# A change to a kernel

A Trainium2 kernel in raw Bass. Each change is traced through the code before it is run; then its result is given, and at the end why.

## The inputs

From the reference program:

~~~python
kernel_name = 'mk_macaron_d2_jaxref_r4_3aaf96'
~~~

The reference program's inputs, by name, type and shape:

~~~text
L0_attn_x: float32 [8, 512, 256]
L0_attn_Wq: float32 [256, 256]
L0_attn_Wk: float32 [256, 256]
L0_attn_Wv: float32 [512, 256]
L0_attn_Wg: float32 [512, 256]
L0_attn_Wgk1: float32 [32, 256]
L0_attn_Wgk2: float32 [256, 32]
L0_attn_bgk2: float32 [256]
L0_attn_Wout: float32 [256, 512]
L0_attn_rms_w: float32 [128]
L0_ffn_w12: float32 [8, 512, 256]
L0_ffn_w3: float32 [8, 256, 256]
L0_ffn_shared_w1: float32 [1024, 256]
L0_ffn_shared_w2: float32 [1024, 256]
L0_ffn_shared_w3: float32 [256, 1024]
L0_ffn_router_w: float32 [8, 256]
L0_ffn_expert_bias: float32 [8]
L1_attn_w_qkv: float32 [768, 256]
L1_attn_b_qkv: float32 [768]
L1_attn_w_out: float32 [256, 256]
L1_attn_b_out: float32 [256]
L1_ffn_W1: float32 [1024, 256]
L1_ffn_b1: float32 [1024]
L1_ffn_W2: float32 [256, 1024]
L1_ffn_b2: float32 [256]
~~~

## The kernel

This version passes the check below. Parts that the changes do not touch are left out, as marked.

~~~python
from contextlib import ExitStack
import concourse.bass as bass
from concourse import mybir
P = 128
D = 256
KT = D // P
NSEQ, SEQ = 8, 512
TPS = SEQ // P
EPS = 1e-5
WS = 64.0
HS = 16.0
NE, HE = 8, 256
HSH = 1024
SU, EU = HSH // P, HE // P
TOPK = 2
REGION = NSEQ * SEQ + P
TILES = NSEQ * SEQ * TOPK // P + NE - 1
TILES += -TILES % 4
DUMP = TILES - NSEQ * SEQ * TOPK // P
ROWS = NE * REGION + DUMP * P
FF = 1024
FU = FF // P
PRODS = 4
RELUS = 4
H, DK, DV = 4, 64, 128
GPAIR = H // 2
LOW = 32
GATE_NORM = 32.0
AH, AD = 16, 16
PAD = 16
QB, KB = 32, 64
NB = SEQ // QB
BPT = P // QB
HG = AH // 4
VF = NB // 2 + 1
VF_FIRST = 5
MASKED = -1e30
ALU = mybir.AluOpType
ACT = mybir.ActivationFunctionType
AX = mybir.AxisListType
# ... lines 41 to 43 left out
LATER = {"w_up": KT * NE * 2 * HE, "w_dn": NE * EU * D, "g_qk": KT * 2 * H * DK, "g_v": KT * H * DV,
         "g_g": KT * H * DV, "g_k1": KT * LOW, "g_k2": H * DK, "a_o": KT * D}
LPS = 2
LCH = sum(LATER.values()) // (NSEQ * LPS)
# ... lines 48 to 50 left out
SUBLAYERS = ("ffn0", "gla", "ffn0", "l1ffn", "win", "l1ffn")
CONST_COLS = {"ident": 128, "ones": 128, "causal": 128, "cumref": 128, "after": 128, "ends": 2, "tri": NE * NE,
              "window": 64, "edge": 2, "heads": 8, "iota": TILES, "regions": NE}
def const_at(name):
    at = 0
    for n, w in CONST_COLS.items():
        if n == name:
            return slice(at, at + w)
        at += w
NCONST = sum(CONST_COLS.values())
def ds(at, n):
    return bass.ds(at, n)
def build(nc, T, out):
    ctx = ExitStack()
    with ctx:
        def sb(name, shape, dt=F32):
            return ctx.enter_context(nc.sbuf_tensor(name, shape, dt))
        def sem(name):
            return ctx.enter_context(nc.semaphore(name))
# ... lines 70 to 73 left out
        def const(name):
            return consts[:, const_at(name)]
        ident = const("ident")
        def pair(name, cols, rows=P):
            return sb(name + "_hi", [rows, cols], F16), sb(name + "_lo", [rows, cols], F16)
# ... lines 79 to 85 left out
        def later_at(name, rows=P):
            at = 0
            for n, w in LATER.items():
                if n == name:
                    return later[0][0:rows, at:at + w], later[1][0:rows, at:at + w]
                at += w
# ... lines 92 to 114 left out
        XW = SEQ + 2 * PAD
        xt_hi = sb("xt_hi", [P, 2, KT, XW], F16)
        xt_lo = sb("xt_lo", [P, 2, KT, XW], F16)
        TOK = slice(PAD, PAD + SEQ)
        WORK = 44416
        work = sb("work", [P, WORK // 4])
        class Carve:
            def __init__(self, base=None):
                self.base = work if base is None else base
                self.room = (4 if base is None else 2) * self.base.shape[1]
                self.at = 0
# ... lines 126 to 141 left out
        ps = ctx.enter_context(nc.psum_tensor("ps", [P, 8, 512], F32))
# ... lines 143 to 146 left out
        NST = 4
# ... lines 148 to 160 left out
        def names(prefix, text):
            return {n: sem(f"{prefix}_{n}") for n in text.split()}
        S = []
        for n, kind in enumerate(SUBLAYERS):
            text = {
# ... lines 166 to 171 left out
                "gla": "t_ready t_hi t_lo qk_ready qk_copied logits_ready lb_ready soft_step g_ready v_ready v_copied "
                       "kt_ready cum_ready exps_ready q_ready k_ready kdec_ready at_ready masked st_ready s_step "
                       "gate_ready gate_done o_ready sq_ready ss_ready orstd_step orstd_ready og_ready ogt_ready "
                       "ogt_hi ogt_lo y_ready y_taken",
# ... lines 176 to 184 left out
        def earlier(n):
            return SUBLAYERS[:n].count("ffn0")
        SPLIT = [("w_sh1", wsh1, KT * HSH), ("w_sh2", wsh2, KT * HSH), ("w_r", wr, KT * NE), ("w_sh3", wsh3, SU * D),
                 ("g_o", go, H * D), ("a_qkv", aqkv, KT * 3 * D)]
        FIRST = 4
        CH = 2048
        TERN = [("w_1", w1q), ("w_2", w2q)]
# ... lines 192 to 194 left out
        def load_of(m):
            return m if m < FIRST else m + len(TERN)
        def load_done(eng, m):
            eng.wait_ge(staged[m % NST], 16 * (m // NST + 1))
        def staging_left(eng):
            eng.wait_ge(w_lo_done, len(SPLIT))
            eng.wait_ge(tern, 10)
        def ffn0_space():
# ... lines 203 to 210 left out
            m.silu, m.prod = r([2, SEQ]), r([PRODS, SEQ])
            m.scores, m.biased, m.mask, m.rank, m.row = (r([TPS, NE]) for _ in range(5))
            m.beats, m.ties = r([TPS, NE, NE]), r([TPS, NE, NE])
            m.onehot, m.picked = r([TOPK, TPS * NE]), r([TOPK, TPS * NE])
# ... lines 215 to 223 left out
        def later_stage(m):
            return yg[:, :, :].rearrange("p t d -> p (t d)")[:, 0:LCH], m.tile_x.rearrange("p v d -> p (v d)")[:, 0:LCH]
        def yg_buffers(n):
            if "ffn0" in SUBLAYERS[n:]:
                return [yg[:, :, :]]
            at = Carve(wup[0])
            return [at([TPS, D]), at([TPS, D])]
        def is_last(g):
            return isinstance(g, int) and g == NSEQ - 1
        def after_ffn0(n):
            return n > 0 and SUBLAYERS[n - 1] == "ffn0"
        def l1ffn_space():
            r = Carve()
            return r([2, FU, SEQ], F16), r([2, FU, SEQ], F16), r([RELUS, SEQ])
# ... lines 238 to 274 left out
        STORE_LAG = 6
        expert_x = nc.dram_tensor("expert_x", (ROWS, D + 1), F32, kind="Internal").ap()
        expert_y = nc.dram_tensor("expert_y", (TILES * P, D), F32, kind="Internal").ap()
        GB = (3, 4, 5, 6)
        QKB = (0, 1, 2, 7)
        SB = (2, 7, 0, 1)
        block = ctx.enter_context(nc.Block())
        def each_sequence(eng, body, peel=False):
            with eng.Fori(0, NSEQ // 2 - peel) as i:
                for u in range(2):
                    body(2 * i + u, u)
            if peel:
                for u in range(2):
                    body(NSEQ - 2 + u, u)
        def each_tile(eng, step, depth):
            def has_of(i):
                return lambda back: 0 <= i - back < TILES
            first = 8
            for i in range(first):
                step(i, i // 4, i % 4, has_of(i))
            with eng.Fori(first // 4, TILES // 4) as b:
                for u in range(4):
                    step(4 * b + u, b, u, lambda back: True)
            for i in range(TILES, TILES + depth):
                step(i, i // 4, i % 4, has_of(i))
        def skewed(eng, step):
            step(0, 0, True, False)
            with eng.Fori(0, NSEQ // 2 - 1) as i:
                step(2 * i + 1, 1, True, True)
                step(2 * i + 2, 0, True, True)
            step(NSEQ - 1, 1, True, True)
            step(NSEQ, 0, False, True)
# ... lines 307 to 340 left out
                def step(i, b, u, has):
                    if has(0):
                        row = sp.value_load(m.table[0:1, ds(i, 1)], min_val=0, max_val=ROWS - P)
                        if not isinstance(i, int) or i >= 4:
                            sp.wait_ge(s["tile_prod"], i - 3 + T0)
                        sp.dma_start(m.tile_x[:, u, :], expert_x[ds(row, P), :]).then_inc(s[f"tile_in{u}"], 16)
                    if has(STORE_LAG):
                        j, v = i - STORE_LAG, (u - STORE_LAG) % 4
                        sp.wait_ge(s["tile_y"], j + 1 + T0)
                        sp.dma_start(expert_y[ds(j * P, P), :], m.t_y[:, v, :]).then_inc(s[f"tile_out{v}"], 16)
# ... lines 351 to 365 left out
            def rstd_of(m):
                pool.wait_ge(mv_ready, m + 1)
                nc.gpsimd.tensor_tensor(rstd[:], mv[:, :, 1], eps[:], ALU.add).then_inc(rstd_step, 1)
                pool.wait_ge(rstd_step, m + 3)
                nc.gpsimd.tensor_tensor(rstd[:], rstd[:], neghalf[:, 0:TPS], ALU.pow).then_inc(rstd_ready, 1)
            def work_left(n):
                if n:
                    pool.wait_ge(x_updated, N0(n))
                else:
                    staging_left(pool)
# ... lines 376 to 390 left out
            def gathers(n):
                for v in range(4):
                    pool.wait_ge(S[n - 1][f"tile_out{v}"], 4 * TILES * (1 + earlier(n - 1)))
                gather(n - 1, 0, 0, yg_buffers(n))
                rstd_of(N0(n))
                gather(n - 1, 1, 1, yg_buffers(n))
            def more_gathers(n, g, u):
                if after_ffn0(n) and not (isinstance(g, int) and g >= NSEQ - 2):
                    gather(n - 1, g + 2, u, yg_buffers(n))
            def l1ffn(n):
                s = S[n]
                def body(g, u):
                    pool.wait_ge(xn_ready, g + N0(n) + 1)
                    for t in range(TPS):
                        ins = nc.gpsimd.tensor_tensor(x[:, ds(g * TPS + t, 1), :], x[:, ds(g * TPS + t, 1), :],
                                                      b2_row[:, None, :], ALU.add)
                    ins.then_inc(s["bias_added"], 1)
                    rstd_of(g + N0(n) + 1)
                    more_gathers(n, g, u)
                each_sequence(pool, body, after_ffn0(n))
# ... lines 411 to 432 left out
            def gla(n):
                s, m = S[n], gla_space()
                work_left(n)
                nc.gpsimd.memset(m.qz, 0.0).then_inc(s["q_ready"], 2)
                def body(g, u):
                    rstd_of(g + N0(n) + 1)
                    more_gathers(n, g, u)
                    pool.wait_ge(s["ss_ready"], g * TPS + TPS)
                    nc.gpsimd.tensor_tensor(m.orstd, m.ss, eps[:, None, :].broadcast_to([P, TPS, H]), ALU.add).then_inc(s["orstd_step"], 1)
                    pool.wait_ge(s["orstd_step"], g + 1)
                    nc.gpsimd.tensor_tensor(m.orstd, m.orstd, neghalf.rearrange("p (a b) -> p a b", b=H), ALU.pow).then_inc(s["orstd_ready"], 1)
                each_sequence(pool, body, after_ffn0(n))
# ... lines 445 to 483 left out
            def halves_hi(which):
                for m in which:
                    name, dst, n = SPLIT[m]
                    load_done(act, load_of(m))
                    nc.scalar.activation(dst[0][:, 0:n], stage[:, load_of(m) % NST, 0:n], ACT.Copy,
                                         scale=rms_col if name == "g_o" else WS).then_inc(w_hi_done, 1)
            def later_hi(m, g, v):
                act.wait_ge(later_in[v], 16 * (g + 1))
                nc.scalar.activation(later[0][:, ds((g * LPS + v) * LCH, LCH)], later_stage(m)[v], ACT.Copy,
                                     scale=WS).then_inc(later_hi_done, 1)
            def xt_hi_of(m, u):
                act.wait_ge(pt_ready, m + 1)
                nc.scalar.activation(xt_hi[:, u, :, TOK], ps[:, 0:KT, :], ACT.Copy).then_inc(xt_hi_ready, 1)
# ... lines 497 to 500 left out
                    def hi(k):
                        act.wait_ge(s["prod_ready"], (g + G0) * SU + k + 3)
                        if k == 0:
                            act.wait_ge(s["y_ready"], (g + G0) * 2 + 2)
                        nc.scalar.activation(m.h_hi[:, k, :], m.prod[:, k % PRODS, :], ACT.Copy).then_inc(s["h_hi_ready"], 1)
# ... lines 506 to 548 left out
                    def hi(k):
                        act.wait_ge(s["relu_ready"], g * FU + k + 1)
                        if k == 0:
                            act.wait_ge(s["y_ready"], g * 2 + 2)
                        nc.scalar.activation(h_hi[:, u, k, :], relu[:, k % RELUS, :], ACT.Copy).then_inc(s["h_hi_ready"], 1)
# ... lines 554 to 567 left out
                def low_queries_keys(g, first=False):
                    act.wait_ge(s["t_ready"], g + 1)
                    nc.scalar.activation(m.t_hi[0:LOW], ps[0:LOW, 2, :], ACT.Copy, scale=1 / WS).then_inc(s["t_hi"], 1)
                    for j in range(2 * GPAIR):
                        act.wait_ge(s["qk_ready"], g * 2 * GPAIR + j + 1)
                        if j == GPAIR and not first:
                            act.wait_ge(s["ss_ready"], g * TPS)
                        dst, p = (m.q, j) if j < GPAIR else (m.k, j - GPAIR)
                        nc.scalar.activation(dst[:, p], ps[:, QKB[j], :], ACT.Copy,
                                             scale=(DK ** -0.5 if j < GPAIR else 1.0) / WS).then_inc(s["qk_copied"], 1)
# ... lines 578 to 613 left out
                def queries_keys(g):
                    for j in range(2 * KT):
                        act.wait_ge(s["qk_ready"], g * 2 * KT + j + 1)
                        f = j % KT
                        dst, b = (m.q[:, f], bq_col) if j < KT else (m.k[:, f, TOK], bk_col)
                        nc.scalar.activation(dst, ps[:, 2 + j, :], ACT.Identity, bias=b[:, f:f + 1],
                                             scale=1 / WS).then_inc(s["qk_copied"], 1)
# ... lines 621 to 638 left out
                def ct_hi(s, m, g, t):
                    act.wait_ge(s["ct_ready"], g * TPS + t + 3)
                    nc.scalar.activation(m.c_hi[:, :, t * P:(t + 1) * P], ps[:, 1, 0:KT * P].rearrange("p (f q) -> p f q", f=KT),
                                         ACT.Copy).then_inc(s["ct_hi"], 1)
# ... lines 643 to 655 left out
        def _(dve):
            def halves_lo(which):
                for m in which:
                    name, dst, n = SPLIT[m]
                    dve.wait_ge(w_hi_done, m + 1)
                    nc.vector.scalar_tensor_tensor(out=dst[1][:, 0:n], in0=stage[:, load_of(m) % NST, 0:n],
                                                   scalar=rms_col if name == "g_o" else WS, in1=dst[0][:, 0:n],
                                                   op0=ALU.mult, op1=ALU.subtract).then_inc(w_lo_done, 1)
            def later_lo(m, g, v):
                at = ds((g * LPS + v) * LCH, LCH)
                dve.wait_ge(later_hi_done, g * LPS + v + 1)
                nc.vector.scalar_tensor_tensor(out=later[1][:, at], in0=later_stage(m)[v], scalar=WS, in1=later[0][:, at],
                                               op0=ALU.mult, op1=ALU.subtract).then_inc(later_lo_done, 1)
# ... lines 669 to 686 left out
            def ln_stats(m, at):
                for t in range(TPS):
                    ins = nc.vector.bn_stats(stats[:, t, :], x[:, ds(at + t, 1), :].rearrange("p a d -> p (a d)"))
                ins.then_inc(ln_step, 1)
                dve.wait_ge(ln_step, m + 1)
                dve.sem_inc(stood, 1)
                for t in range(TPS):
                    ins = nc.vector.bn_aggr(mv[:, t, :], stats[:, t, :])
                ins.then_inc(mv_ready, 1)
            def ln_scale(m, at, first=False):
                dve.wait_ge(mv_ready, m + 1)
                dve.wait_ge(rstd_ready, m + 1)
                if not first:
                    dve.wait_ge(pt_ready, m)
                for t in range(TPS):
                    ins = nc.vector.tensor_scalar(xn[:, t, 0:D], x[:, ds(at + t, 1), :].rearrange("p a d -> p (a d)"),
                                                  mv[:, t, 0:1], rstd[:, t:t + 1], ALU.subtract, ALU.mult)
                ins.then_inc(xn_ready, 1)
            def xt_lo_of(m, u):
                dve.wait_ge(xt_hi_ready, m + 1)
                nc.vector.tensor_tensor(xt_lo[:, u, :, TOK], ps[:, 0:KT, :], xt_hi[:, u, :, TOK], ALU.subtract).then_inc(xt_lo_ready, 1)
            def next_at(g):
                return ((g + 1) % NSEQ) * TPS
            def integer_rows(n, q, u):
                nc.vector.tensor_scalar(gather_rows[:, u], expert_rows[:, :, ds(q * TPS, TPS)], 0.0, None,
                                        ALU.add).then_inc(S[n]["rows_step"], 1)
            def combine(n, q, u):
                s, G0 = S[n], earlier(n) * NSEQ
                dve.wait_ge(s["gathered0"], 16 * TPS * (q + 1 + G0))
                dve.wait_ge(s["gathered1"], 16 * TPS * (q + 1 + G0))
                integer_rows(n, q + 2, u)
                b = yg_buffers(n + 1)
                xs = x[:, ds(q * TPS, TPS), :]
                nc.vector.tensor_tensor(xs, xs, b[u % len(b)], ALU.add).then_inc(s["combined"], 1)
                dve.wait_ge(s["combined"], q + 1 + G0)
                dve.sem_inc(stood, 1)
            def next_stats(n, g, u):
                if after_ffn0(n) and not is_last(g):
                    combine(n - 1, g + 1, 1 - u)
                ln_stats(g + N0(n) + 1, next_at(g))
            def ffn0(n):
# ... lines 728 to 731 left out
                GSTEPS, TAB_STEPS = 13, 20
# ... lines 733 to 742 left out
                def body(g, u):
                    step = [0]
                    def link(ins):
                        step[0] += 1
                        ins.then_inc(s["gate_step"], 1)
                        dve.wait_ge(s["gate_step"], (g + G0) * GSTEPS + step[0])
                    def choose():
# ... lines 750 to 757 left out
                        link(nc.vector.tensor_reduce(m.rank, m.beats, AX.X, ALU.add))
                        nc.vector.tensor_scalar(m.mask, m.rank, float(TOPK), None, ALU.is_lt).then_inc(s["mask_ready"], 1)
                        for r in range(TOPK):
                            ins = nc.vector.tensor_scalar(m.onehot[:, r], m.rank.rearrange("p t e -> p (t e)"), float(r), None,
# ... lines 762 to 782 left out
                    def lo(k):
                        dve.wait_ge(s["h_hi_ready"], (g + G0) * SU + k + 1)
                        nc.vector.tensor_tensor(m.h_lo[:, k, :], m.prod[:, k % PRODS, :], m.h_hi[:, k, :],
                                                ALU.subtract).then_inc(s["h_lo_ready"], 1)
                    def take(half):
                        dve.wait_ge(s["y_ready"], (g + G0) * 2 + half + 3)
                        xs = x[:, ds(g * TPS + 2 * half, 2), :]
                        nc.vector.scalar_tensor_tensor(out=xs, in0=ps[:, 6 + half, :].rearrange("p (t d) -> p t d", t=2),
                                                       scalar=0.5 / (WS * HS), in1=xs, op0=ALU.mult,
                                                       op1=ALU.add).then_inc(s["y_taken"], 1)
# ... lines 793 to 822 left out
                    def link(ins):
                        done[0] += 1
                        ins.then_inc(s["tab_step"], 1)
                        dve.wait_ge(s["tab_step"], done[0] + earlier(n) * TAB_STEPS)
# ... lines 827 to 886 left out
                        if not isinstance(j, int) or j >= 4:
                            dve.wait_ge(s[f"tile_out{v}"], 16 * (b - (1 if u < 3 else 0)) + 4 * T0)
                        nc.vector.tensor_scalar(m.t_y[:, v], ps[:, 6 + v % 2, 0:D], 0.5 / (WS * HS), None,
                                                ALU.mult).then_inc(s["tile_y"], 1)
                each_tile(dve, step, 3)
                dve.wait_ge(s["tile_y"], TILES + T0)
                dve.sem_inc(x_updated, NSEQ)
                combine(n, 0, 0)
                ln_stats(N0(n + 1), 0)
                ln_scale(N0(n + 1), 0)
                xt_lo_of(N0(n + 1), 0)
            def l1ffn(n):
                s = S[n]
                h_hi, h_lo, relu = l1ffn_space()
                dve.sem_inc(s["h_lo_ready"], RELUS)
                dve.sem_inc(s["y_taken"], 2)
                def step(g, u, up, down):
                    if up:
                        up_part(g, u)
                    if down:
                        down_part(g - 1, u, up)
                    else:
                        xt_lo_of(g + N0(n) + 1, 1 - u)
                def up_part(g, u):
                    for k in range(FU):
                        dve.wait_ge(s["h_hi_ready"], g * FU + k + 1)
                        nc.vector.tensor_tensor(h_lo[:, u, k, :], relu[:, k % RELUS, :], h_hi[:, u, k, :],
                                                ALU.subtract).then_inc(s["h_lo_ready"], 1)
                        if k == 0:
                            next_stats(n, g, u)
                        if k == 4:
                            ln_scale(g + N0(n) + 1, next_at(g))
                def down_part(g, u, next_one):
                    for half in range(2):
                        if half and next_one:
                            xt_lo_of(g + N0(n) + 2, 1 - u)
                        dve.wait_ge(s["y_ready"], g * 2 + half + 5)
                        dve.wait_ge(s["bias_added"], g + 1)
                        xs = x[:, ds(g * TPS + 2 * half, 2), :]
                        nc.vector.scalar_tensor_tensor(out=xs, in0=ps[:, 6 + half, :].rearrange("p (t d) -> p t d", t=2),
                                                       scalar=0.5, in1=xs, op0=ALU.mult, op1=ALU.add).then_inc(s["y_taken"], 1)
                    dve.wait_ge(s["y_taken"], g * 2 + 4)
                    dve.sem_inc(x_updated, 1)
                skewed(dve, step)
            def gla(n):
                s, m = S[n], gla_space()
                dve.sem_inc(s["y_taken"], 2)
                def low(g):
                    dve.wait_ge(s["t_hi"], g + 1)
                    nc.vector.scalar_tensor_tensor(out=m.t_lo[0:LOW], in0=ps[0:LOW, 2, :], scalar=1 / WS, in1=m.t_hi[0:LOW],
                                                   op0=ALU.mult, op1=ALU.subtract).then_inc(s["t_lo"], 1)
                def body(g, u):
                    step = [0]
                    def link(ins):
                        step[0] += 1
                        ins.then_inc(s["s_step"], 1)
                        dve.wait_ge(s["s_step"], g * (1 + 2 * TPS) + step[0])
                    for j, b in enumerate((2, 7)):
                        dve.wait_ge(s["logits_ready"], g * 2 + j + 1)
                        nc.vector.scalar_tensor_tensor(
                            out=m.lb[:, 2 * j:2 * j + 2], in0=ps[:, b, :].rearrange("p (t d) -> p t d", t=2), scalar=1 / WS,
                            in1=bgk_row[:, None, :].broadcast_to([P, 2, H * DK]), op0=ALU.mult, op1=ALU.add).then_inc(s["lb_ready"], 1)
                    next_stats(n, g, u)
                    dve.wait_ge(s["soft_step"], g * 3 + 3)
                    nc.vector.scalar_tensor_tensor(out=m.lb, in0=m.lb, scalar=0.0, in1=m.soft, op0=ALU.min,
                                                   op1=ALU.subtract).then_inc(s["g_ready"], 1)
                    ln_scale(g + N0(n) + 1, next_at(g))
                    dve.wait_ge(s["exps_ready"], g * 4 + 2)
                    for j, b in enumerate((2, 7)):
                        dve.wait_ge(s["kt_ready"], g * 2 + j + 1)
                        sl = m.soft[:, 2 * j:2 * j + 2]
                        nc.vector.scalar_tensor_tensor(out=sl, in0=ps[:, b, :].rearrange("p (t d) -> p t d", t=2), scalar=1 / WS,
                                                       in1=sl, op0=ALU.mult, op1=ALU.mult).then_inc(s["kdec_ready"], 1)
                    xt_lo_of(g + N0(n) + 1, 1 - u)
                    dve.wait_ge(s["exps_ready"], g * 4 + 3)
                    for h in range(2):
                        sl = slice(h * DK, (h + 1) * DK)
                        nc.vector.tensor_tensor(m.qz[sl, :, h], m.q[sl], m.up[sl], ALU.mult).then_inc(s["q_ready"], 1)
                    dve.wait_ge(s["exps_ready"], g * 4 + 4)
                    nc.vector.tensor_tensor(m.k, m.k, m.down, ALU.mult).then_inc(s["k_ready"], 1)
                    dve.wait_ge(s["q_ready"], g * 2 + 4)
                    link(nc.vector.memset(m.s, 0.0))
                    for c in range(TPS):
                        for p in range(GPAIR):
                            ins = nc.vector.tensor_scalar(m.states[:, c, p], m.s[:, p], m.ends[:, p, c, 0:1], None, ALU.mult)
                        link(ins)
                        dve.wait_ge(s["st_ready"], g * TPS + c + 1)
                        for p in range(GPAIR):
                            for h in range(2):
                                sl = slice(h * DK, (h + 1) * DK)
                                at = (2 * p + h) * DV
                                ins = nc.vector.scalar_tensor_tensor(
                                    out=m.s[sl, p], in0=m.s[sl, p], scalar=m.ends[sl, p, c, 1:2],
                                    in1=ps[sl, SB[c], at:at + DV], op0=ALU.mult, op1=ALU.add)
                        link(ins)
                        dve.wait_ge(s["at_ready"], g * TPS + c + 1)
                        nc.vector.tensor_tensor(m.att[:, c].rearrange("p (h t) -> p h t", h=H), ps[:, GB[c], :].rearrange("p (h t) -> p h t", h=H),
                                                const("causal")[:, None, :].broadcast_to([P, H, P]), ALU.mult).then_inc(s["masked"], 1)
                    for c in range(TPS):
                        dve.wait_ge(s["sq_ready"], g * TPS + c + 1)
                        nc.vector.tensor_reduce(m.ss[:, c], m.squares[:, c % 2].rearrange("p (h e) -> p h e", h=H), AX.X,
                                                ALU.add).then_inc(s["ss_ready"], 1)
                    if not is_last(g):
                        low(g + 1)
                    dve.wait_ge(s["orstd_ready"], g + 1)
                    dve.wait_ge(s["gate_done"], g * TPS + TPS)
                    for c in range(TPS):
                        for h in range(H):
                            sl = slice(h * DV, (h + 1) * DV)
                            ins = nc.vector.scalar_tensor_tensor(out=m.gate[:, c, sl], in0=ps[:, GB[c], sl],
                                                                 scalar=m.orstd[:, c, h:h + 1], in1=m.gate[:, c, sl],
                                                                 op0=ALU.mult, op1=ALU.mult)
                        ins.then_inc(s["og_ready"], 1)
                    for c in range(TPS):
                        dve.wait_ge(s["ogt_hi"], g * TPS + c + 1)
                        nc.vector.tensor_tensor(m.o_lo[:, c].rearrange("p h t -> p (h t)"), ps[:, SB[c], :],
                                                m.o_hi[:, c].rearrange("p h t -> p (h t)"), ALU.subtract).then_inc(s["ogt_lo"], 1)
                    for half in range(2):
                        dve.wait_ge(s["y_ready"], g * 2 + half + 1)
                        xs = x[:, ds(g * TPS + 2 * half, 2), :]
                        nc.vector.scalar_tensor_tensor(out=xs, in0=ps[:, 3 + half, :].rearrange("p (t d) -> p t d", t=2),
                                                       scalar=1 / WS, in1=xs, op0=ALU.mult, op1=ALU.add).then_inc(s["y_taken"], 1)
                    dve.wait_ge(s["y_taken"], g * 2 + 4)
                    dve.sem_inc(x_updated, 1)
                low(0)
                each_sequence(dve, body, True)
            def win(n):
                s, m = S[n], win_space()
                dve.wait_ge(s["zeroed"], 1)
                dve.sem_inc(s["y_taken"], 2)
                def body(g, u):
                    def softmax(t):
                        i = t % 2
                        sc = ps[:, 2:4, :].rearrange("p a (b k) -> p (a b) k", k=KB)
                        dve.wait_ge(s["sc_ready"], g * TPS + t + 3)
                        nc.vector.tensor_reduce(m.mx, sc, AX.X, ALU.max).then_inc(s["mx_ready"], 1)
                        dve.wait_ge(s["mx_ready"], g * TPS + t + 1)
                        nc.vector.tensor_tensor(m.p[:, i], sc, m.mx[:, :, None].broadcast_to([P, BPT * KT * 2, KB]),
                                                ALU.subtract).then_inc(s["sub_ready"], 1)
                    def sums(t):
                        dve.wait_ge(s["exp_ready"], g * TPS + t + 1)
                        nc.vector.tensor_reduce(m.sum, m.p[:, t % 2], AX.X, ALU.add).then_inc(s["sum_ready"], 1)
                        dve.wait_ge(s["sum_ready"], g * TPS + t + 1)
                        nc.vector.reciprocal(m.rl, m.sum).then_inc(s["rl_ready"], 1)
                    def normalize(t):
                        dve.wait_ge(s["c_ready"], g * TPS + t + 1)
                        dve.wait_ge(s["rl_ready"], g * TPS + t + 1)
                        dve.wait_ge(s["ct_ready"], g * TPS + t + 1)
                        for b in range(BPT):
                            to = slice(b * QB, (b + 1) * QB)
                            for h in range(4):
                                sl = slice(h * QB, (h + 1) * QB)
                                own = slice(h * AD, (h + 1) * AD)
                                c = ps[sl, 6 + b // 2, b % 2 * D:(b % 2 + 1) * D].rearrange("p (a k) -> p a k", k=4 * AD)
                                ins = nc.vector.tensor_tensor(
                                    m.ctx[to, t % 2].rearrange("p (a k) -> p a k", k=4 * AD)[:, :, own], c[:, :, own],
                                    m.rl[sl, 4 * b:4 * b + 4, None].broadcast_to([QB, 4, AD]), ALU.mult)
                        ins.then_inc(s["cn_ready"], 1)
                    def ct_lo(t):
                        dve.wait_ge(s["ct_hi"], g * TPS + t + 1)
                        sl = slice(t * P, (t + 1) * P)
                        nc.vector.tensor_tensor(m.c_lo[:, :, sl], ps[:, 1, 0:KT * P].rearrange("p (f q) -> p f q", f=KT),
                                                m.c_hi[:, :, sl], ALU.subtract).then_inc(s["ct_lo"], 1)
                    ln_stats(g + N0(n) + 1, next_at(g))
                    for j in range(VF):
                        if j == VF_FIRST:
                            softmax(0)
                        dve.wait_ge(s["v_ready"], g * VF + j + 1)
                        for h in range(2):
                            w = 2 * (j - 1 + h)
                            if not 0 <= w < NB:
                                continue
                            sl = slice(h * KB, (h + 1) * KB)
                            ins = nc.vector.scalar_tensor_tensor(
                                out=m.vz[sl, w:w + 2].rearrange("p w f d -> p (w f) d")[:, :, sl],
                                in0=ps[sl, 4 + j % 4, :].rearrange("p (w d) -> p w d", d=P)[:, :, sl], scalar=1 / WS,
                                in1=bv_row[sl].rearrange("p (w d) -> p w d", d=P)[:, :, sl], op0=ALU.mult, op1=ALU.add)
                        ins.then_inc(s["v_copied"], 1)
                    dve.wait_ge(s["v_copied"], g * (VF + 2) + VF)
                    for e, w in enumerate((0, NB - 1)):
                        nc.vector.tensor_scalar(m.vz[:, w], m.vz[:, w], const("edge")[:, e:e + 1], None,
# ... lines 1068 to 1103 left out
        def _(pe):
            def mm3(out_, a, b, start, stop):
                nc.tensor.matmul(out_, a[0], b[0], start=start, stop=False)
                nc.tensor.matmul(out_, a[0], b[1], start=False, stop=False)
                return nc.tensor.matmul(out_, a[1], b[0], start=False, stop=stop)
            def both(w, sl):
                return w[0][:, sl], w[1][:, sl]
            def xt(u, k, sl=slice(0, SEQ)):
                sl = slice(PAD + sl.start, PAD + sl.stop)
                return xt_hi[:, u, k, sl], xt_lo[:, u, k, sl]
            def transposes(m):
                pe.wait_ge(xn_ready, m + 1)
                for k in range(KT):
                    for t in range(TPS):
                        ins = nc.tensor.transpose(ps[:, k, t * P:(t + 1) * P], xn[:, t, k * P:(k + 1) * P], ident)
                ins.then_inc(pt_ready, 1)
            def xt_ready(m):
                pe.wait_ge(xt_hi_ready, m + 1)
                pe.wait_ge(xt_lo_ready, m + 1)
            def ffn0(n):
# ... lines 1124 to 1128 left out
                def router(g, u):
                    xt_ready(g + N0(n))
                    for t in range(TPS):
                        for k in range(KT):
                            ins = mm3(ps[:, 0, t * NE:(t + 1) * NE], xt(u, k, slice(t * P, (t + 1) * P)),
                                      both(wr, slice(k * NE, (k + 1) * NE)), k == 0, k == KT - 1)
                    ins.then_inc(s["router_ready"], 1)
                def positions(g):
                    pe.wait_ge(s["mask_ready"], (g + G0) + 1)
                    pos, total = ps[:, 0, 64:64 + TPS * NE], ps[:, 0, 96:96 + NE]
                    nc.tensor.matmul(pos, const("causal"), m.mask.rearrange("p t e -> p (t e)"), start=True, stop=False,
                                     skip_group_check=True)
                    for t in range(TPS - 1):
                        nc.tensor.matmul(pos[:, (t + 1) * NE:].rearrange("p (t e) -> p t e", e=NE), const("ones"),
                                         m.mask[:, t:t + 1].broadcast_to([P, TPS - 1 - t, NE]), start=False, stop=(t == TPS - 2),
                                         skip_group_check=True)
                    for t in range(TPS):
                        ins = nc.tensor.matmul(total, const("ones"), m.mask[:, t], start=(t == 0), stop=(t == TPS - 1),
                                               skip_group_check=True)
                    ins.then_inc(s["pos_ready"], 1)
                def body(g, u):
                    def up(q):
                        b = 2 + 2 * (q % 2)
                        pe.wait_ge(s["prod_ready"], (g + G0) * SU + q + 1)
                        for half in range(2):
                            for k in range(KT):
                                w = both((wsh1, wsh2)[half], slice(k * HSH + q * P, k * HSH + (q + 1) * P))
                                ins = mm3(ps[:, b + half, :], w, xt(u, k), k == 0, k == KT - 1)
                        ins.then_inc(s["up_ready"], 1)
                    def down(half):
                        pe.wait_ge(s["y_taken"], (g + G0) * 2 + half + 1)
                        for t in range(2 * half, 2 * half + 2):
                            sl = slice(t * P, (t + 1) * P)
                            for q in range(SU):
                                if t == 0 and q >= SU - 2:
                                    pe.wait_ge(s["h_hi_ready"], (g + G0) * SU + q + 1)
                                    pe.wait_ge(s["h_lo_ready"], (g + G0) * SU + q + 1 + PRODS)
                                ins = mm3(ps[:, 6 + half, (t % 2) * D:(t % 2 + 1) * D], (h[0][:, q, sl], h[1][:, q, sl]),
                                          both(wsh3, slice(q * D, (q + 1) * D)), q == 0, q == SU - 1)
                        ins.then_inc(s["y_ready"], 1)
# ... lines 1169 to 1189 left out
                def columns(u, back):
                    return pe.snap((now if u >= back else past)[(u - back) % 4], min_val=0, max_val=(NE - 1) * 2 * HE)
# ... lines 1192 to 1239 left out
                def step(g, u, up, down):
                    if up:
                        up_part(g, u)
                    if down:
                        down_part(g - 1, 1 - u, up)
                    else:
                        transposes(g + N0(n) + 1)
                def up_part(g, u):
                    xt_ready(g + N0(n))
                    for q in range(FU):
                        if q >= 4 or not isinstance(g, int) or g:
                            pe.wait_ge(s["relu_ready"], g * FU + q - 3)
                        for k in range(KT):
                            w = w1q[:, k * FF + q * P:k * FF + (q + 1) * P]
                            nc.tensor.matmul(ps[:, 2 + q % 4, :], w, xt_hi[:, u, k, TOK], start=(k == 0), stop=False)
                            ins = nc.tensor.matmul(ps[:, 2 + q % 4, :], w, xt_lo[:, u, k, TOK], start=False, stop=(k == KT - 1))
                        ins.then_inc(s["up_ready"], 1)
# ... lines 1257 to 1260 left out
                        if half and next_one:
                            transposes(g + N0(n) + 2)
                        pe.wait_ge(s["y_taken"], g * 2 + half + 1)
                        for t in range(2 * half, 2 * half + 2):
                            sl = slice(t * P, (t + 1) * P)
                            for q in range(FU):
                                o = ps[:, 6 + half, (t % 2) * D:(t % 2 + 1) * D]
                                w = w2q[:, q * D:(q + 1) * D]
                                nc.tensor.matmul(o, h_hi[:, u, q, sl], w, start=(q == 0), stop=False)
                                ins = nc.tensor.matmul(o, h_lo[:, u, q, sl], w, start=False, stop=(q == FU - 1))
                        ins.then_inc(s["y_ready"], 1)
                skewed(pe, step)
            def gla(n):
                s, m = S[n], gla_space()
                def project(u, out_, w, c, n_, transposed=None):
                    for k in range(KT):
                        wk = both(w, slice(k * (w[0].shape[1] // KT) + c, k * (w[0].shape[1] // KT) + c + n_))
                        if transposed is None:
                            ins = mm3(out_, wk, xt(u, k), k == 0, k == KT - 1)
                        else:
                            ins = mm3(out_, xt(u, k, slice(transposed * P, (transposed + 1) * P)), wk, k == 0, k == KT - 1)
                    return ins
                def low_queries_keys(g, u):
                    xt_ready(g + N0(n))
                    project(u, ps[0:LOW, 2, :], gk1, 0, LOW).then_inc(s["t_ready"], 1)
                    for j in range(2 * GPAIR):
                        if j == GPAIR:
                            pe.wait_ge(s["t_hi"], g + 1)
                            pe.wait_ge(s["t_lo"], g + 1)
                        project(u, ps[:, QKB[j], :], gqk, j * P, P).then_inc(s["qk_ready"], 1)
                def body(g, u):
                    pe.wait_ge(s["qk_copied"], (g + 1) * 2 * GPAIR)
                    for j, b in enumerate((2, 7)):
                        for t in range(2):
                            sl = slice((2 * j + t) * P, (2 * j + t + 1) * P)
                            ins = mm3(ps[:, b, t * H * DK:(t + 1) * H * DK], (m.t_hi[0:LOW, sl], m.t_lo[0:LOW, sl]),
                                      (gk2[0][:, :], gk2[1][:, :]), True, True)
                        ins.then_inc(s["logits_ready"], 1)
                    for c in range(TPS):
                        if c < 2:
                            pe.wait_ge(s["y_taken"], g * 2 + c + 1)
                        project(u, ps[:, GB[c], :], gv, 0, H * DV, c).then_inc(s["v_ready"], 1)
                    for j, b in enumerate((2, 7)):
                        pe.wait_ge(s["lb_ready"], g * 2 + j + 1)
                        for t in range(2):
                            ins = project(u, ps[:, b, t * H * DK:(t + 1) * H * DK], gqk, H * DK, H * DK, 2 * j + t)
                        ins.then_inc(s["kt_ready"], 1)
                    pe.wait_ge(s["g_ready"], g + 1)
                    pe.wait_ge(s["v_copied"], g * TPS + TPS)
                    for p in range(GPAIR):
                        for c in range(TPS):
                            gp = m.lb[:, c, p * P:(p + 1) * P]
                            nc.tensor.matmul(ps[:, 3 + p, c * P:(c + 1) * P], gp, const("cumref"), start=True, stop=True)
                            at = (p * TPS + c) * 2
                            nc.tensor.matmul(ps[:, 0, at:at + 2], gp, const("ends"), start=True, stop=True)
                    for c in range(TPS):
                        ins = nc.tensor.matmul(ps[:, 5 + c // 2, (c % 2) * 256:(c % 2 + 1) * 256], const("after"), m.lb[:, c],
                                               start=True, stop=True)
                    ins.then_inc(s["cum_ready"], 1)
                    pe.wait_ge(s["exps_ready"], g * 4 + 1)
                    transposes(g + N0(n) + 1)
                    pe.wait_ge(s["kdec_ready"], g * 2 + 2)
                    for c in range(TPS):
                        if c == 2:
                            xt_ready(g + N0(n) + 1)
                        for p in range(GPAIR):
                            ins = nc.tensor.matmul(ps[:, SB[c], p * 256:(p + 1) * 256], m.soft[:, c, p * P:(p + 1) * P],
                                                   m.v[:, c, p * 256:(p + 1) * 256], start=True, stop=True)
                        ins.then_inc(s["st_ready"], 1)
                    pe.wait_ge(s["q_ready"], g * 2 + 4)
                    pe.wait_ge(s["k_ready"], g + 1)
                    for c in range(TPS):
                        sl = slice(c * P, (c + 1) * P)
                        for p in range(GPAIR):
                            ins = nc.tensor.matmul(ps[:, GB[c], p * 256:(p + 1) * 256], m.k[:, p, sl], m.qz[:, p, :, sl],
                                                   start=True, stop=True)
                        ins.then_inc(s["at_ready"], 1)
                    for c in range(TPS):
                        pe.wait_ge(s["masked"], g * TPS + c + 1)
                        project(u, ps[:, GB[c], :], gg, 0, H * DV, c).then_inc(s["gate_ready"], 1)
                    for c in range(TPS):
                        pe.wait_ge(s["gate_done"], g * TPS + c + 1)
                        for h in range(H):
                            o = ps[:, GB[c], h * DV:(h + 1) * DV]
                            nc.tensor.matmul(o, m.att[:, c, h * P:(h + 1) * P], m.v[:, c, h * DV:(h + 1) * DV],
                                             start=True, stop=False)
                            ins = nc.tensor.matmul(o, m.qz[:, h // 2, h % 2, c * P:(c + 1) * P], m.states[:, c, h // 2],
                                                   start=False, stop=True)
                        ins.then_inc(s["o_ready"], 1)
                    if not is_last(g):
                        low_queries_keys(g + 1, 1 - u)
                        pe.wait_ge(s["qk_copied"], (g + 2) * 2 * GPAIR)
                    for c in range(TPS):
                        pe.wait_ge(s["og_ready"], g * TPS + c + 1)
                        for h in range(H):
                            ins = nc.tensor.transpose(ps[:, SB[c], h * P:(h + 1) * P], m.gate[:, c, h * DV:(h + 1) * DV], ident)
                        ins.then_inc(s["ogt_ready"], 1)
                    for half in range(2):
                        pe.wait_ge(s["ogt_hi"], g * TPS + 2 * half + 2)
                        pe.wait_ge(s["ogt_lo"], g * TPS + 2 * half + 2)
                        for t in range(2):
                            c = 2 * half + t
                            for h in range(H):
                                ins = mm3(ps[:, 3 + half, t * D:(t + 1) * D], (m.o_hi[:, c, h], m.o_lo[:, c, h]),
                                          both(go, slice(h * D, (h + 1) * D)), h == 0, h == H - 1)
                        ins.then_inc(s["y_ready"], 1)
                low_queries_keys(0, 0)
                each_sequence(pe, body, True)
            def win(n):
                s, m = S[n], win_space()
                pe.sem_inc(s["sc_ready"], 2)
                pe.sem_inc(s["ct_ready"], 2)
                pe.wait_ge(s["zeroed"], 1)
                def queries_keys(g, u):
                    xt_ready(g + N0(n))
                    for j in range(2 * KT):
                        for k in range(KT):
                            c = k * 3 * D + j * P
                            ins = mm3(ps[:, 2 + j, :], both(aqkv, slice(c, c + P)), xt(u, k), k == 0, k == KT - 1)
                        ins.then_inc(s["qk_ready"], 1)
                def body(g, u):
                    def scores(t):
                        pe.wait_ge(s["qz_ready"], g * TPS + t + 1)
                        for b in range(2):
                            nc.tensor.matmul(ps[:, 2 + b, :], ident16[:], window16[:], start=True, stop=False, skip_group_check=True)
                            for w in range(2):
                                for f in range(KT):
                                    for hg in range(2):
                                        blk = 2 * b + w
                                        at = ((w * KT + f) * 2 + hg) * KB
                                        key = (t * BPT + blk) * QB
                                        ins = nc.tensor.matmul(
                                            ps[:, 2 + b, at:at + KB], m.qz[:, t % 2 * KT + f, blk, 4 * hg:4 * hg + 4].rearrange("p h q -> p (h q)"),
                                            m.k[:, f, key:key + KB], start=False, stop=True, skip_group_check=True)
                        ins.then_inc(s["sc_ready"], 1)
                    def turn(t):
                        pe.wait_ge(s["exp_ready"], g * TPS + t + 1)
                        if t == 0:
                            pe.wait_ge(s["v_copied"], g * (VF + 2) + VF + 2)
                        for j in range(BPT * KT):
                            ins = nc.tensor.transpose(ps[:, 4 + j // 4, (j % 4) * P:(j % 4 + 1) * P],
                                                      m.p[:, t % 2, 2 * j:2 * j + 2].rearrange("p a b -> p (a b)"), ident)
                        ins.then_inc(s["pt_ready"], 1)
                    def values(t):
                        pe.wait_ge(s["pt_copied"], g * TPS + t + 1)
                        if t >= 1:
                            pe.wait_ge(s["cn_ready"], g * TPS + t)
                        for j in range(BPT * KT):
                            w = m.pt[:, t % 2, j]
                            ins = nc.tensor.matmul(ps[:, 6 + j // 4, (j % 4) * P:(j % 4 + 1) * P], w,
                                                   m.vz[:, t * BPT + j // KT, j % KT], start=True, stop=True)
                        ins.then_inc(s["c_ready"], 1)
                    def context(t):
                        pe.wait_ge(s["cn_ready"], g * TPS + t + 1)
                        if t >= 1:
                            pe.wait_ge(s["ct_lo"], g * TPS + t)
                        for f in range(KT):
                            ins = nc.tensor.transpose(ps[:, 1, f * P:(f + 1) * P], m.ctx[:, t % 2, f * P:(f + 1) * P], ident)
                        ins.then_inc(s["ct_ready"], 1)
                    for j in range(VF):
                        if j == VF_FIRST:
                            pe.wait_ge(s["qk_copied"], g * 2 * KT + 2 * KT)
                            scores(0)
                        if j in (2, 3):
                            pe.wait_ge(s["y_taken"], g * 2 + j - 1)
                        if j < 2:
                            pe.wait_ge(s["qk_copied"], g * 2 * KT + KT + j + 1)
                        if j >= 4:
                            pe.wait_ge(s["v_copied"], g * (VF + 2) + j - 3)
                        for w in range(2):
                            at = (2 * j + w) * QB
                            lhs, half = slice(at - 2 * QB, at - 2 * QB + P), slice(0, P)
# ... lines 1433 to 1501 left out
    def tiles(w):
        k, n = w.shape
        return np.ascontiguousarray(w.reshape(k // P, P, n).transpose(1, 0, 2).reshape(P, -1))
    def down(v):
        return v.reshape(-1, P).T
# ... lines 1507 to 1531 left out
def kernel(**inputs):
    import numpy as np
    import concourse.bacc as bacc
    from concourse.bass_utils import run_bass_kernel_spmd
    nc = bacc.Bacc("TRN2", target_bir_lowering=False, num_devices=1)
    arrays = laid_out(np, {k: np.asarray(v) for k, v in inputs.items()})
    T = {n: nc.dram_tensor(f"in_{n}", v.shape, mybir.dt.from_np(v.dtype), kind="ExternalInput").ap()
         for n, v in arrays.items()}
    out = nc.dram_tensor("out_x", (NSEQ * SEQ, D), F32, kind="ExternalOutput").ap()
    build(nc, T, out)
    r = run_bass_kernel_spmd(nc, [{f"in_{n}": v for n, v in arrays.items()}], core_ids=[0])
    return r.results[0]["out_x"].reshape(NSEQ, SEQ, D)
~~~

## The check

Each version is built for the chip and then run in the instruction-level simulator with its race detector on. The run must end, and the outputs must be finite and agree with the reference within bounds. A version can fail by a data race, a semaphore race, a deadlock, NaN or inf, wrong values, a read of memory that it has not written, or a refusal by the build. The simulator fills memory that was never written with NaN and refuses most reads of bytes that still belong to an earlier tile.

## Change 1, to the kernel above

~~~diff
--- before.py
+++ after.py
@@ -966,7 +966,7 @@
                     nc.vector.tensor_tensor(m.k, m.k, m.down, ALU.mult).then_inc(s["k_ready"], 1)
                     dve.wait_ge(s["q_ready"], g * 2 + 4)
                     link(nc.vector.memset(m.s, 0.0))
-                    for c in range(TPS):
+                    def state(c):
                         for p in range(GPAIR):
                             ins = nc.vector.tensor_scalar(m.states[:, c, p], m.s[:, p], m.ends[:, p, c, 0:1], None, ALU.mult)
                         link(ins)
@@ -979,9 +979,18 @@
                                     out=m.s[sl, p], in0=m.s[sl, p], scalar=m.ends[sl, p, c, 1:2],
                                     in1=ps[sl, SB[c], at:at + DV], op0=ALU.mult, op1=ALU.add)
                         link(ins)
+                    def mask(c):
                         dve.wait_ge(s["at_ready"], g * TPS + c + 1)
                         nc.vector.tensor_tensor(m.att[:, c].rearrange("p (h t) -> p h t", h=H), ps[:, GB[c], :].rearrange("p (h t) -> p h t", h=H),
                                                 const("causal")[:, None, :].broadcast_to([P, H, P]), ALU.mult).then_inc(s["masked"], 1)
+                    state(0)
+                    state(1)
+                    mask(0)
+                    mask(1)
+                    state(2)
+                    mask(2)
+                    mask(3)
+                    state(3)
                     for c in range(TPS):
                         dve.wait_ge(s["sq_ready"], g * TPS + c + 1)
                         nc.vector.tensor_reduce(m.ss[:, c], m.squares[:, c % 2].rearrange("p (h e) -> p h e", h=H), AX.X,
@@ -1340,6 +1349,7 @@
                         project(u, ps[:, GB[c], :], gg, 0, H * DV, c).then_inc(s["gate_ready"], 1)
                     for c in range(TPS):
                         pe.wait_ge(s["gate_done"], g * TPS + c + 1)
+                        pe.wait_ge(s["s_step"], g * (1 + 2 * TPS) + 2 + 2 * c)
                         for h in range(H):
                             o = ps[:, GB[c], h * DV:(h + 1) * DV]
                             nc.tensor.matmul(o, m.att[:, c, h * P:(h + 1) * P], m.v[:, c, h * DV:(h + 1) * DV],
@@ -1347,6 +1357,7 @@
                             ins = nc.tensor.matmul(o, m.qz[:, h // 2, h % 2, c * P:(c + 1) * P], m.states[:, c, h // 2],
                                                    start=False, stop=True)
                         ins.then_inc(s["o_ready"], 1)
+                    pe.wait_ge(s["s_step"], (g + 1) * (1 + 2 * TPS))
                     if not is_last(g):
                         low_queries_keys(g + 1, 1 - u)
                         pe.wait_ge(s["qk_copied"], (g + 2) * 2 * GPAIR)
~~~

### Trace

1. The hunks, in order.
 - DVE, `gla` body: `for c in range(TPS):` becomes `def state(c):`. It touches `m.states`, `m.s`, `m.ends`, PSUM banks `SB = (2, 7, 0, 1)`, `st_ready` and `s_step`.
 - DVE: the masking becomes `def mask(c):`, touching `m.att`, banks `GB = (3, 4, 5, 6)`, `at_ready` and `masked`. The calls run state 0, state 1, mask 0, mask 1, state 2, mask 2, mask 3, state 3.
 - PE, output loop: added `pe.wait_ge(s["s_step"], g * (1 + 2 * TPS) + 2 + 2 * c)`.
 - PE, after that loop: added `pe.wait_ge(s["s_step"], (g + 1) * (1 + 2 * TPS))`.

2. Python scoping of the new functions. `state` assigns `ins`, `sl` and `at` as its own locals, and uses `link`, `m`, `s` and `g` from the enclosing body. `mask` returns nothing and its `then_inc` sits on the instruction. Later loops that use `ins` or `sl` assign them first. No name is read unset.

3. `s_step` count. For g = 0: `link(nc.vector.memset(m.s, 0.0))` gives 1. `state(0)` links after `m.states[:, 0]` (2) and after the `m.s` update (3). `state(1)` gives 4 and 5, `state(2)` 6 and 7, `state(3)` 8 and 9. States are still called in the order 0, 1, 2, 3, so the counter inside `link` agrees with the wait `g * (1 + 2 * TPS) + step[0]`. `1 + 2 * TPS` is 9. For g = 3 the values are 28 to 36, and for g = 7 they are 64 to 72. The masks do not touch `s_step`.

4. Does the `m.s` recurrence survive? `state(1)` reads `m.s` written by `state(0)`. The second `link` in `state(0)` holds DVE until that increment has arrived. `mask(0)` and `mask(1)` stand between `state(1)` and `state(2)`, but neither reads nor writes `m.s`. Within one state, the scaled copy reads `m.s`, then `link(ins)` waits, then `m.s` is overwritten. Only the last of the two copies carries the increment; the vector queue is strict FIFO, as the Trainium skill's PSUM page says, and the pair is unchanged. The recurrence keeps its values.

5. Does PE read `m.states[:, c]` too early? Formerly `masked` value c + 1 followed both links of state c. Now `mask(3)` precedes `state(3)`, so `masked` at 4 says nothing of `m.states[:, 3]`. PE reaches the output matmul for c = 3 with the added wait at g * 9 + 8. At g = 0 that is 8, the first link of `state(3)`, attached to the second of the two copies. For c = 0, 1, 2 the waits are 2, 4 and 6, each the corresponding copy link. For g = 7, c = 3 it is 71, which is 63 + 8. The new wait restores the order that was lost for `m.states[:, 3]`.

6. Can the new waits be met by a different increment? In the printed lines all `s_step` increments come from DVE's `link`, one at a time, each waited on by DVE before the next. A value therefore names one instruction. No printed line clears the semaphore or adds to it by `sem_inc`. The counting is unambiguous.

7. Is there a cycle? `state(3)` waits for `st_ready` at g * 4 + 4, which PE posts before all attention matmuls. `mask(c)` waits for `at_ready`, which PE posts for all four chunks after only `q_ready` and `k_ready`; DVE posted those before the memset. The attention loop contains no wait on `masked`. PE then waits on `masked` 1 to 4 in its gate loop: DVE needs nothing from the gate loop to reach `mask(3)` or `state(3)`. The wait at (g + 1) * 9 is met by `state(3)` alone, before DVE's `sq_ready` wait. On the last trip, 72 is reached in the same way although `low_queries_keys` is skipped. Nothing waits in a circle.

8. PSUM banks of `SB`. `state(3)` reads bank 1 and may now run while PE projects gates into banks 3 to 6 and forms outputs there. Those are other banks. Who next writes banks 2, 7, 0, 1? `low_queries_keys(g + 1)` writes bank 2, then `QKB = (0, 1, 2, 7)`, and the output transposes write `SB[c]`. Both come after the wait for (g + 1) * 9, the completion of the last `m.s` update. When `is_last(g)` holds, the wait is outside the `if` and still protects the transposes. The bank reuse is ordered.

9. PSUM banks of `GB`. PE overwrites `GB[c]` by the gate projection only after `masked` reaches g * 4 + c + 1. Masks still run in the order 0, 1, 2, 3, so the count names chunk c. With `mask(3)` reading bank 6, PE may write bank 3, 4 or 5: no shared bank. `mask(1)` before `state(2)` waits for `at_ready` g * 4 + 2, so bank 4 holds finished data.

10. `m.ends`. `state(3)` reads `m.ends[..., 3, 1:2]` later than before. The next writer belongs to the exponentials for sequence g + 1, in lines left out. Their PSUM input is `ps[:, 0, at:at + 2]`, which PE writes in body g + 1 before `cum_ready`, behind PE's wait for all nine steps of g. If those exponentials take that input, as their data requires, the read is over. The next `m.s` memset is later on DVE itself.

11. `m.att` and `m.states` reuse. DVE for g + 1 writes them after passing `y_ready` for g, which PE posts after all output matmuls of g. That holds as before.

12. What is newly concurrent? ACT's gate for c = 3 and squares for c = 0 and c = 1 may now overlap `state(3)`, since PE's output for c = 0 needs only step 2. Would they share bytes with `m.s`, `m.ends` or `m.states`? `gla_space` and ACT's gate and square lines are left out. Gates 0 to 2 could already overlap `state(3)`, and outputs still read `m.states` while squares are formed, which leaves only `m.s` and `m.ends` as candidates. No printed line shows an overlay on them.

13. Operand legality. The vector instructions are the same with the same shapes; `mask` has one PSUM input and one SBUF constant. The new waits use register expressions in g of the form already used on PE, such as `(g + 2) * 2 * GPAIR`. No memory grows.

14. Weighing. No fault was found. The riskiest new access is PE's read of `m.states[:, 3]`, closed by the wait for g * 9 + 8; next is the rewriting of bank 1, closed by the wait for (g + 1) * 9. The remaining doubt is the unseen buffer layout. The forecast is that the version passes.

Verdict before the run: it passes the check (chance of passing: 91 in 100).

### Result

The version passed the check.

## Why change 1 passed

A near version failed with a data race:

~~~text
PsumBankConflict: PSUM bank conflict (core 0): PE WRITE(ps) and the earlier DVE READ(ps) both use PSUM bank 1, partitions 0-31, and nothing orders them: the earlier instruction is DVE instruction #799 and engine PE is only synchronized with DVE instructions through #796.
[cut]
~~~

From that version to this one:

~~~diff
--- before.py
+++ after.py
@@ -1358,4 +1358,5 @@
                                                    start=False, stop=True)
                         ins.then_inc(s["o_ready"], 1)
+                    pe.wait_ge(s["s_step"], (g + 1) * (1 + 2 * TPS))
                     if not is_last(g):
                         low_queries_keys(g + 1, 1 - u)
~~~

The place most easily broken is PSUM bank 1. `SB = (2, 7, 0, 1)`, so `state(3)` reads bank 1 in its `m.s` update. With `QKB = (0, 1, 2, 7)`, PE writes bank 1 in `low_queries_keys(g + 1, 1 - u)`.

In the kernel before the change, mask 3 came after state 3 on DVE, so PE's wait on `masked` covered that read. The change puts `mask(3)` before `state(3)`, and `masked` no longer covers it. The added wait at `g * (1 + 2 * TPS) + 2 + 2 * c` reaches only the copy into `m.states[:, 3]` (8 for g = 0). The update follows that copy.

`pe.wait_ge(s["s_step"], (g + 1) * (1 + 2 * TPS))` asks for 9 at g = 0, the update's own increment. Without it, the near version failed on a PE write against a DVE read of bank 1, with PE synchronized through #796 and the read at #799. Likely #796 is that copy, #799 one of the h = 0 updates, and the write the j = 1 projection.

The message states the missing order. The PSUM page of the Trainium skill gives the rule behind it: two engines must be kept apart by bank and quadrant. The later transposes into `SB[3]` also wait on `og_ready`, which DVE posts after `state(3)`.

On a chip. No chip run of this version is shown, and a pass in the simulator leaves that open.

The trace in hindsight. The forecast was right. Step 8 decided it: it names banks 2, 7, 0, 1, the next writers, and the wait for (g + 1) * 9, which is the line the near version lacks. Step 5 correctly closes the read of `m.states[:, 3]` at g * 9 + 8.

Step 12 is false in "PE's output for c = 0 needs only step 2". PE has by then passed the gate loop's `masked` waits up to g * 4 + 4, so `mask(3)` is done and `state(2)` has linked g * 9 + 7. The overlap with `state(3)` that it infers still exists.

Steps 10 and 12 rested on left-out lines. The pass settles their doubt about `m.ends` and overlays for the simulated run only.

To carry over. When a reordering moves a PSUM read behind the instruction whose semaphore used to cover it, find the next writer of that bank on another engine and check that its wait covers the read's completion, not only an earlier step of the same chain.
